# Conditioned residual stack of per-sample channel mixes and fixed grouped convolutions

A Trainium2 kernel in raw Bass, and a series of changes to it. Each change is traced through the code, then its result is given.

The kernel applies four layers to each of B samples: layers 0 and 2 mix all channels with a matrix built per sample from softmax attention, and layers 1 and 3 are grouped convolutions written as matmuls over time phases. Values and weights are split into a high and a low float32r part, and tensor accumulates three products per term in the eight banks of `ps`. Every engine runs the same software pipeline, in which tensor's step i handles layers 0 and 1 of sample i, layer 2 of sample i-1 and layer 3 of sample i-2; steps -1 to 2 and the last four are unrolled around a `Fori` loop. Scalar writes the high parts (vector those of the input), vector and gpsimd the low parts, and sync moves inputs, mixing matrices (through `scratch`) and outputs. Counting semaphores such as `mm`, `low_set`, `m_set`, `phases_set`, `moved` and `out_done` order each producer before its reader and each reader before the next write.

## The inputs

The reference program's inputs, by name, type and shape:

~~~text
x: float32 [128, 128, 2048]
cond_128: float32 [128, 128]
fside_S_0: float32 [128]
L0_cond_W0: float32 [128, 128]
L0_cond_b0: float32 [128]
L0_cond_W1: float32 [128, 128]
L0_cond_b1: float32 [128]
L0_cond_W2: float32 [128, 8]
L0_cond_b2: float32 [8]
L0_cond_weight: float32 [8, 128, 128, 1]
L0_cond_bias_k: float32 [8, 128]
L1_cond_weight: float32 [128, 32, 9]
L1_cond_c_weight: float32 [128, 128]
L2_cond_W0: float32 [128, 128]
L2_cond_b0: float32 [128]
L2_cond_W1: float32 [128, 128]
L2_cond_b1: float32 [128]
L2_cond_W2: float32 [128, 8]
L2_cond_b2: float32 [8]
L2_cond_weight: float32 [8, 128, 128, 1]
L2_cond_bias_k: float32 [8, 128]
L3_cond_weight: float32 [128, 32, 9]
L3_cond_c_weight: float32 [128, 128]
~~~

## The kernel

This version passes the check below.

~~~python
import concourse.bass as bass
from concourse import mybir
from contextlib import ExitStack
def build_cond_resid(nc, x, small, mix_w, mix_b, conv_w, consts, scratch, out):
    fp32 = mybir.dt.float32
    f32r = mybir.dt.float32r
    ALU = mybir.AluOpType
    ACT = mybir.ActivationFunctionType
    AX_X = mybir.AxisListType.X
    B, C, T = x.shape
    PH = 4
    G = 4
    CG = C // G
    N = T // PH
    OFF = 3
    K = mix_b.shape[0]
    NL = 4
    HALO = N + 2
    SHIFTS = OFF * PH
    HIGH, LOW = 0, 1
    MIXES, CONVS = (0, 2), (1, 3)
    FIRST = 5 * 128 + 4 + 4 * K
    COLUMN, WIDTH = (0, 1, G + 1, G + 2), (1, G, 1, G)
    ctx = ExitStack()
    with ctx:
        def sb(name, shape, dt=fp32):
            return ctx.enter_context(nc.sbuf_tensor(name, shape, dt))
        def sem(name):
            return ctx.enter_context(nc.semaphore(name))
        x_t = sb("x_t", [128, G, N])
        xp = sb("xp", [128, 2, G, N], f32r)
        y1 = sb("y1", [128, 2, PH, HALO], f32r)
        y2 = sb("y2", [128, 2, G, N], f32r)
        y3 = sb("y3", [128, 2, PH, HALO], f32r)
        o_ph = sb("o_ph", [128, G, N])
        o_t = sb("o_t", [128, T])
        mix_sb = {l: sb(f"mix_sb{l}", [128, C, K + 1]) for l in MIXES}
        prod = {l: sb(f"prod{l}", [128, C, K + 1]) for l in MIXES}
        m_sum = {l: sb(f"m_sum{l}", [128, C]) for l in MIXES}
        m_raw = {l: sb(f"m_raw{l}", [128, G, C]) for l in MIXES}
        m_parts = {l: sb(f"m_parts{l}", [128, 2, G, C], f32r) for l in MIXES}
        bias = [sb(f"bias{l}", [128, WIDTH[l]]) for l in range(NL)]
        conv_raw = {l: sb(f"conv_raw{l}", [128, SHIFTS * 128]) for l in CONVS}
        conv_parts = {l: sb(f"conv_parts{l}", [128, 2, SHIFTS, 128], f32r) for l in CONVS}
        bias_table = sb("bias_table", [128, B, sum(WIDTH)])
        att_table = sb("att_table", [128, B, len(MIXES), K + 1])
        ps = ctx.enter_context(nc.psum_tensor("ps", [128, 8, N], fp32))
        consts_sb = sb("consts_sb", [128, 160])
        ident = consts_sb[:, 0:128]
        ident_g = consts_sb[:, 128:160]
        def flat(tile, pattern):
            return tile[:].rearrange(f"lane {pattern} -> lane ({pattern})")
        room = sb("room", [128, small.shape[1]])
        taken = [0]
        def part_of(shape):
            width = 1
            for n in shape[1:]:
                width *= n
            first = taken[0]
            taken[0] += width
            view = room[0:shape[0], first:first + width]
            names = "abcd"[:len(shape) - 1]
            return view if len(shape) == 2 else view.rearrange(
                f"p ({' '.join(names)}) -> p {' '.join(names)}", **dict(zip(names, shape[1:])))
        emb_sb = part_of([128, B])
        mlp_w_sb = part_of([128, 4, 128])
        mlp_b_sb = part_of([128, 4])
        w2_sb = part_of([128, 2, K])
        b2_sb = part_of([128, 2, K])
        assert taken[0] == FIRST
        ctx_w_sb = part_of([128, 2, G, 128])
        side_sb = part_of([128, G])
        assert taken[0] == small.shape[1]
        mix_b_sb = sb("mix_b_sb", [K, 2, 128])
        hidden0 = sb("hidden0", [128, 2, B])
        hidden1 = sb("hidden1", [128, 2, B])
        att_sb = sb("att_sb", [128, 2, K])
        att_t = sb("att_t", [K, 2, B])
        logits = sb("logits", [128, 2, K])
        expo = sb("expo", [128, 2, K])
        top, neg_max, total, inv = (sb(n, [128, 2]) for n in ("top", "neg_max", "total", "inv"))
        spare = sb("spare", [128, 1])
        first_in, ctx_in, mix_b_in = sem("first_in"), sem("ctx_in"), sem("mix_b_in")
        mix_in = {l: sem(f"mix_in{l}") for l in MIXES}
        conv_in = {l: sem(f"conv_in{l}") for l in CONVS}
        hid0_mm, ctx_mm, hid1_mm = sem("hid0_mm"), sem("ctx_mm"), sem("hid1_mm")
        logit_mm, att_mm, att_t_mm, mix_b_mm = sem("logit_mm"), sem("att_mm"), sem("att_t_mm"), sem("mix_b_mm")
        hid0_set, hid1_set, expo_set = sem("hid0_set"), sem("hid1_set"), sem("expo_set")
        conv_high_set, mix_b_read = sem("conv_high_set"), sem("mix_b_read")
        table_act, table_dve = sem("table_act"), sem("table_dve")
        dve_chain = sem("dve_chain")
        logits_set, ctx_read, att_set = sem("logits_set"), sem("ctx_read"), sem("att_set")
        att_t_set = sem("att_t_set")
        conv_ident_set, conv_set = sem("conv_ident_set"), sem("conv_set")
        scaled = {l: sem(f"scaled{l}") for l in MIXES}
        summed = {l: sem(f"summed{l}") for l in MIXES}
        stored = {l: sem(f"stored{l}") for l in MIXES}
        spare_set, ones_set, zeros_set = sem("spare_set"), sem("ones_set"), sem("zeros_set")
        x_in = sem("x_in")
        m_in = {l: sem(f"m_in{l}") for l in (0, 2)}
        out_done = sem("out_done")
        mm = [sem(f"mm{l}") for l in range(NL)]
        x_high_set, x_low_set = sem("x_high_set"), sem("x_low_set")
        high_set = [sem(f"high_set{l}") for l in range(3)]
        low_set = [sem(f"low_set{l}") for l in range(3)]
        phases_set = sem("phases_set")
        moved = sem("moved")
        out_act, out_dve = sem("out_act"), sem("out_dve")
        m_high_set = {l: sem(f"m_high_set{l}") for l in (0, 2)}
        m_set = {l: sem(f"m_set{l}") for l in (0, 2)}
        bias_set = [sem(f"bias_set{l}") for l in range(NL)]
        def steps(step):
            for i in range(-1, 3):
                step(i, False)
        def last_steps(step):
            for i in range(B - 2, B + 2):
                step(i, False)
        def has(i, inner, lag):
            return inner or 0 <= i - lag < B
        def nth(j, k):
            return 4 * j + k + 1
        def is_last(i):
            return i - 2 == B - 1
        def by_phase(q):
            return ps[:, q, :].rearrange("c (m p) -> c p m", p=PH)
        MOVES = (("act", "act", "dve", "dve"),) * G
        def moves(e):
            return [(g, p) for g in range(G) for p in range(PH) if MOVES[g][p] == e]
        def block(g, p):
            return (o_t[CG * g:CG * (g + 1), :].rearrange("c (n p) -> c p n", p=PH)[:, p, :],
                    o_ph[CG * p:CG * (p + 1), g, :])
        def last_out(g, p):
            return flat(x_t, "g n")[CG * g:CG * (g + 1), :].rearrange("c (n p) -> c p n", p=PH)[:, p, :]
        def segment(part, q):
            return y1[:, part, :, 1 + q * (N // PH):1 + (q + 1) * (N // PH)]
        blk = ctx.enter_context(nc.Block())
        @blk.sync
        def _(sp):
            def load_x(j):
                for q in range(G):
                    sp.dma_start(x_t[CG * q:CG * (q + 1)],
                                 x[j].rearrange("(g c) (q n) -> q c g n", g=G, q=G)[q]).then_inc(x_in, 16)
            def store_matrix(layer, j):
                sp.wait_ge(summed[layer], j + 1)
                sp.dma_start(scratch[layer // 2][bass.ds(j, 1)].rearrange("s c o -> (s c) o"), m_sum[layer][:]).then_inc(stored[layer], 16)
            def load_matrix(layer, j, first):
                if not first and layer == 0:
                    sp.wait_ge(m_set[layer], j)
                sp.wait_ge(stored[layer], 16 * (j + 1))
                if not first and layer == 2:
                    sp.wait_ge(m_set[layer], j)
                for q in range(G):
                    sp.dma_start(m_raw[layer][CG * q:CG * (q + 1)],
                                 scratch[layer // 2][bass.ds(j, 1)].rearrange("s (g c) o -> (s c) g o", g=G)).then_inc(m_in[layer], 16)
            sp.dma_start(room[:, 0:FIRST], small[:, 0:FIRST]).then_inc(first_in, 16)
            sp.dma_start(consts_sb[:], consts).then_inc(first_in, 16)
            load_x(0)
            sp.dma_start(conv_raw[1][:], conv_w[0]).then_inc(conv_in[1], 16)
            sp.dma_start(mix_sb[0][:], mix_w[0]).then_inc(mix_in[0], 16)
            sp.dma_start(mix_b_sb[:], mix_b).then_inc(mix_b_in, 16)
            sp.dma_start(room[:, FIRST:], small[:, FIRST:]).then_inc(ctx_in, 16)
            sp.dma_start(mix_sb[2][:], mix_w[1]).then_inc(mix_in[2], 16)
            sp.dma_start(conv_raw[3][:], conv_w[1]).then_inc(conv_in[3], 16)
            store_matrix(0, 0)
            def step(i, inner):
                if has(i, inner, -1):
                    load_matrix(0, i + 1, not inner and i == -1)
                if has(i, inner, 0):
                    load_matrix(2, i, not inner and i == 0)
                if has(i, inner, -2):
                    store_matrix(0, i + 2)
                if has(i, inner, -1):
                    store_matrix(2, i + 1)
                if has(i, inner, -2):
                    sp.wait_ge(x_low_set, 4 * (i + 2))
                    load_x(i + 2)
                if has(i, inner, 2) and (inner or not is_last(i)):
                    sp.wait_ge(moved, G * PH * (i - 1))
                    sp.dma_start(out[i - 2], o_t[:]).then_inc(out_done, 16)
                if not inner and is_last(i):
                    for g in range(G):
                        sp.wait_ge(out_act, 2 * (g + 1))
                        sp.wait_ge(out_dve, 2 * (g + 1))
                        sp.dma_start(out[i - 2][CG * g:CG * (g + 1)],
                                     flat(x_t, "g n")[CG * g:CG * (g + 1)]).then_inc(out_done, 16)
            steps(step)
            with sp.Fori(3, B - 2) as i:
                step(i, True)
            last_steps(step)
            sp.wait_ge(out_done, 16 * (B - 1 + G))
        @blk.tensor
        def _(pe):
            pe.wait_ge(first_in, 32)
            for l in range(2):
                nc.tensor.matmul(ps[:, l, 0:B], mlp_w_sb[:, 2 * l, :], emb_sb, start=True, stop=True).then_inc(hid0_mm, 1)
            for l in range(2):
                pe.wait_ge(hid0_set, l + 1)
                nc.tensor.matmul(ps[:, 2 + l, 0:B], mlp_w_sb[:, 2 * l + 1, :], hidden0[:, l, :], start=True, stop=True).then_inc(hid1_mm, 1)
            for l in range(2):
                pe.wait_ge(hid1_set, l + 1)
                nc.tensor.matmul(ps[:, 4 + l, 0:K], hidden1[:, l, :], w2_sb[:, l, :], start=True, stop=True).then_inc(logit_mm, 1)
            for l in range(2):
                pe.wait_ge(att_set, l + 1)
                for k in range(K):
                    last = nc.tensor.matmul(ps[:, 6 - 2 * l + k // 4, k % 4 * B:(k % 4 + 1) * B],
                                            att_sb[:, l, k:k + 1].broadcast_to([128, 128]), ident, start=True, stop=True)
                    if k % 4 == 3:
                        last.then_inc(att_mm, 1)
            for l in range(2):
                nc.tensor.matmul(ps[0:K, l, 0:B], att_sb[:, l, :], ident, start=True, stop=True).then_inc(att_t_mm, 1)
            pe.wait_ge(mix_b_in, 16)
            for l in range(2):
                pe.wait_ge(att_t_set, l + 1)
                nc.tensor.matmul(ps[:, 2 + l, 0:B], mix_b_sb[:, l, :], att_t[:, l, :], start=True, stop=True).then_inc(mix_b_mm, 1)
            pe.wait_ge(ctx_in, 16)
            pe.wait_ge(table_act, 1)
            pe.wait_ge(table_dve, 1)
            for l in range(2):
                for g in range(G):
                    last = nc.tensor.matmul(ps[:, 6 + l, g * B:(g + 1) * B], ctx_w_sb[:, l, g, :], emb_sb, start=True, stop=True)
                last.then_inc(ctx_mm, 1)
            pe.wait_ge(mix_b_read, 2)
            PASSES = ((HIGH, HIGH), (HIGH, LOW), (LOW, HIGH))
            MIX, CONV = G * len(PASSES), SHIFTS * len(PASSES)
            ROUNDS = 2 * (MIX + CONV)
            LAG = 3
            def mix(layer, j, t, k, src, wait_src, wait_bank):
                rows = slice(CG * t, CG * (t + 1))
                g, n = divmod(k, len(PASSES))
                m, a = PASSES[n]
                if t == 0 and k == 0:
                    pe.wait_ge(m_set[layer], j + 1)
                if t == 0 and n == 0:
                    pe.wait_ge(wait_src, nth(j, g))
                if k == 0:
                    wait_bank(t)
                ins = nc.tensor.matmul(ps[:, t, :], m_parts[layer][rows, m, g, :], src[rows, a, g, :],
                                       start=(k == 0), stop=(k == MIX - 1))
                if k == MIX - 1:
                    ins.then_inc(mm[layer], 1)
            def conv(layer, j, t, k, src, wait_src, wait_bank):
                rows = slice(CG * t, CG * (t + 1))
                s, n = divmod(k, len(PASSES))
                p_in, q = divmod(s, OFF)
                w, a = PASSES[n]
                if t == 0 and n == 0 and q == 0:
                    wait_src(p_in)
                if k == 0:
                    wait_bank(t)
                ins = nc.tensor.matmul(ps[:, 4 + t, :], conv_parts[layer][rows, w, PH * q + p_in, :], src[rows, a, p_in, q:q + N],
                                       start=(k == 0), stop=(k == CONV - 1))
                if k == CONV - 1:
                    ins.then_inc(mm[layer], 1)
            def tile_round(i, inner, t, r):
                now, last, before = has(i, inner, 0), has(i, inner, 1), has(i, inner, 2)
                def free0(q):
                    if inner or i >= 2:
                        pe.wait_ge(low_set[2], nth(i - 2, q))
                def free3(g):
                    if last:
                        pe.wait_ge(low_set[1], nth(i - 1, g))
                    elif before:
                        pe.wait_ge(phases_set, nth(i - 3, g))
                def free2(p):
                    if now:
                        pe.wait_ge(low_set[0], nth(i, p))
                    elif last:
                        pe.wait_ge(low_set[2], nth(i - 2, p))
                def free1(g):
                    if before:
                        pe.wait_ge(phases_set, nth(i - 2, g))
                    elif last:
                        pe.wait_ge(low_set[1], nth(i - 1, g))
                def ready3(p):
                    if p == 0 and not inner and i == 2:
                        pe.wait_ge(conv_set, 2)
                    pe.wait_ge(low_set[2], nth(i - 2, p))
                def ready1(p):
                    if p == 0:
                        if not inner and i == 0:
                            pe.wait_ge(zeros_set, 1)
                            pe.wait_ge(conv_set, 1)
                            pe.wait_ge(table_act, 2)
                            pe.wait_ge(table_dve, 2)
                            pe.wait_ge(ctx_read, 2)
                        pe.wait_ge(low_set[0], nth(i, G - 1))
                if r < MIX:
                    if now:
                        mix(0, i, t, r, xp, x_low_set, free0)
                elif r < MIX + CONV:
                    if before:
                        conv(3, i - 2, t, r - MIX, y3, ready3, free3)
                elif r < 2 * MIX + CONV:
                    if last:
                        mix(2, i - 1, t, r - MIX - CONV, y2, low_set[1], free2)
                elif now:
                    conv(1, i, t, r - 2 * MIX - CONV, y1, ready1, free1)
            def step(i, inner):
                for r in range(ROUNDS):
                    for t in range(G):
                        own = r - LAG * t
                        if own >= 0:
                            tile_round(i, inner, t, own)
                        elif inner or i >= 0:
                            tile_round(i - 1, inner, t, own + ROUNDS)
            steps(step)
            with pe.Fori(3, B - 2) as i:
                step(i, True)
            last_steps(step)
        @blk.scalar
        def _(act):
            act.wait_ge(spare_set, 1)
            nc.scalar.activation(spare[:], spare[:], ACT.Gelu)
            act.wait_ge(first_in, 32)
            for l in range(2):
                act.wait_ge(hid0_mm, l + 1)
                nc.scalar.activation(hidden0[:, l, :], ps[:, l, 0:B], ACT.Gelu, bias=mlp_b_sb[:, 2 * l:2 * l + 1]).then_inc(hid0_set, 1)
            for l in range(2):
                act.wait_ge(hid1_mm, l + 1)
                nc.scalar.activation(hidden1[:, l, :], ps[:, 2 + l, 0:B], ACT.Gelu,
                                     bias=mlp_b_sb[:, 2 * l + 1:2 * l + 2]).then_inc(hid1_set, 1)
            for l in range(2):
                act.wait_ge(logits_set, l + 1)
                nc.scalar.activation(expo[:, l, :], logits[:, l, :], ACT.Exp, bias=neg_max[:, l:l + 1],
                                     accum_out=total[:, l:l + 1]).then_inc(expo_set, 1)
            def conv_high_part(layer):
                act.wait_ge(conv_ident_set, layer // 2 + 1)
                nc.scalar.copy(flat(conv_parts[layer], "w s m")[:, 0:SHIFTS * 128], conv_raw[layer][:]).then_inc(conv_high_set, 1)
            conv_high_part(1)
            for l in range(2):
                act.wait_ge(att_mm, 2 * l + 1)
                nc.scalar.copy(att_table[:, :, l, 0:4].rearrange("c j k -> c k j"),
                               ps[:, 6 - 2 * l, :].rearrange("c (k j) -> c k j", k=4)).then_inc(table_act, 1)
            for l in range(2):
                act.wait_ge(mix_b_mm, l + 1)
                nc.scalar.copy(bias_table[:, :, COLUMN[2 * l]], ps[:, 2 + l, 0:B]).then_inc(mix_b_read, 1)
            for l in range(2):
                act.wait_ge(ctx_mm, l + 1)
                for g in range(G):
                    last = nc.scalar.activation(bias_table[:, :, COLUMN[2 * l + 1] + g], ps[:, 6 + l, g * B:(g + 1) * B],
                                                ACT.Identity, bias=side_sb[:, g:g + 1])
                last.then_inc(ctx_read, 1)
            def high(layer, j, k, dst, src, first):
                act.wait_ge(mm[layer], nth(j, k))
                if k == 0:
                    act.wait_ge(bias_set[layer], j + 1)
                    if not first:
                        act.wait_ge(mm[layer + 1], 4 * j)
                nc.scalar.activation(dst, src, ACT.Identity,
                                     bias=bias[layer][:, k % WIDTH[layer]:k % WIDTH[layer] + 1]).then_inc(high_set[layer], 1)
            def matrix_high(layer, j, first):
                act.wait_ge(m_in[layer], 16 * G * (j + 1))
                if not first:
                    act.wait_ge(mm[layer], 4 * j)
                nc.scalar.copy(m_parts[layer][:, HIGH], m_raw[layer][:]).then_inc(m_high_set[layer], 1)
            def step(i, inner):
                now, last, before = has(i, inner, 0), has(i, inner, 1), has(i, inner, 2)
                if last:
                    for g in range(G):
                        high(1, i - 1, g, y2[:, HIGH, g, :], ps[:, 4 + g, :], not inner and i == 1)
                if now:
                    for q in range(G):
                        high(0, i, q, segment(HIGH, q), by_phase(q), not inner and i == 0)
                if has(i, inner, -1):
                    matrix_high(0, i + 1, not inner and i == -1)
                if before:
                    final = not inner and is_last(i)
                    for g in range(G):
                        act.wait_ge(mm[3], nth(i - 2, g))
                        if g == 0:
                            act.wait_ge(bias_set[3], i - 1)
                            if final:
                                act.wait_ge(x_low_set, 4 * B)
                            elif inner or i > 2:
                                act.wait_ge(moved, G * PH * (i - 2))
                        if final:
                            for p in range(2):
                                rows = slice(CG * p, CG * (p + 1))
                                nc.scalar.activation(last_out(g, p), ps[rows, 4 + g, :], ACT.Identity,
                                                     bias=bias[3][rows, g:g + 1]).then_inc(out_act, 1)
                        else:
                            nc.scalar.activation(o_ph[:, g, :], ps[:, 4 + g, :], ACT.Identity,
                                                 bias=bias[3][:, g:g + 1]).then_inc(phases_set, 1)
                if not inner and i == 0:
                    conv_high_part(3)
                if last:
                    for p in range(PH):
                        high(2, i - 1, p, y3[:, HIGH, p, 1:N + 1], ps[:, p, :], not inner and i == 1)
                if now:
                    matrix_high(2, i, not inner and i == 0)
                if before and (inner or not is_last(i)):
                    if inner or i > 2:
                        act.wait_ge(out_done, 16 * (i - 2))
                    act.wait_ge(phases_set, 4 * (i - 1))
                    for g, p in moves("act"):
                        nc.scalar.copy(*block(g, p)).then_inc(moved, 1)
            steps(step)
            with act.Fori(3, B - 2) as i:
                step(i, True)
            last_steps(step)
        @blk.vector
        def _(dve):
            chained = [0]
            def chain(ins):
                chained[0] += 1
                ins.then_inc(dve_chain, 1)
                dve.wait_ge(dve_chain, chained[0])
            def x_high(j, first):
                dve.wait_ge(x_in, 16 * G * (j + 1))
                if not first:
                    dve.wait_ge(mm[0], 4 * j)
                for g in range(G):
                    nc.vector.tensor_copy(xp[:, HIGH, g, :], x_t[:, g, :]).then_inc(x_high_set, 1)
            def conv_identity(layer):
                dve.wait_ge(conv_in[layer], 16)
                shifts = conv_raw[layer][:].rearrange("p (s m) -> p s m", s=SHIFTS)
                for p in range(PH):
                    own = shifts[:, PH + p, CG * p:CG * (p + 1)]
                    last = nc.vector.tensor_tensor(own, own, ident_g, ALU.add)
                last.then_inc(conv_ident_set, 1)
            def conv_low_part(layer):
                dve.wait_ge(conv_high_set, layer // 2 + 1)
                parts = flat(conv_parts[layer], "w s m")
                nc.vector.tensor_tensor(parts[:, SHIFTS * 128:], conv_raw[layer][:], parts[:, 0:SHIFTS * 128].bitcast(fp32),
                                        ALU.subtract).then_inc(conv_set, 1)
            def att_rows(l):
                dve.wait_ge(att_mm, 2 * l + 2)
                nc.vector.tensor_copy(att_table[:, :, l, 4:K].rearrange("c j k -> c k j"),
                                      ps[:, 7 - 2 * l, :].rearrange("c (k j) -> c k j", k=4)).then_inc(table_dve, 1)
            def matrix(layer, j, first):
                l = layer // 2
                if layer == 0:
                    if first:
                        dve.wait_ge(mix_in[layer], 16)
                        dve.wait_ge(ones_set, 1)
                        dve.wait_ge(table_act, l + 1)
                        dve.wait_ge(table_dve, l + 1)
                    else:
                        dve.wait_ge(summed[layer], j)
                    nc.vector.tensor_tensor(prod[layer][:], mix_sb[layer][:],
                                            att_table[:, bass.ds(j, 1), l, :].broadcast_to([128, C, K + 1]),
                                            ALU.mult).then_inc(scaled[layer], 1)
                dve.wait_ge(scaled[layer], j + 1)
                if not first:
                    dve.wait_ge(stored[layer], 16 * j)
                nc.vector.tensor_reduce(m_sum[layer][:], prod[layer][:], AX_X, ALU.add).then_inc(summed[layer], 1)
            dve.wait_ge(first_in, 32)
            x_high(0, True)
            for l in range(2):
                dve.wait_ge(logit_mm, l + 1)
                chain(nc.vector.tensor_tensor(logits[:, l, :], ps[:, 4 + l, 0:K], b2_sb[:, l, :], ALU.add))
                chain(nc.vector.reduce_max(top[:, l:l + 1], logits[:, l, :], AX_X))
                nc.vector.tensor_scalar(neg_max[:, l:l + 1], top[:, l:l + 1], -1.0, None, ALU.mult).then_inc(logits_set, 1)
            for l in range(2):
                dve.wait_ge(expo_set, l + 1)
                chain(nc.vector.reciprocal(inv[:, l:l + 1], total[:, l:l + 1]))
                nc.vector.tensor_scalar(att_sb[:, l, :], expo[:, l, :], inv[:, l:l + 1], None, ALU.mult).then_inc(att_set, 1)
            conv_identity(1)
            att_rows(0)
            matrix(0, 0, True)
            for l in range(2):
                dve.wait_ge(att_t_mm, l + 1)
                nc.vector.tensor_copy(att_t[:, l, :], ps[0:K, l, 0:B]).then_inc(att_t_set, 1)
            att_rows(1)
            conv_low_part(1)
            def low(layer, j, k, dst, src, high):
                dve.wait_ge(high_set[layer], nth(j, k))
                nc.vector.scalar_tensor_tensor(out=dst, in0=src, scalar=bias[layer][:, k % WIDTH[layer]:k % WIDTH[layer] + 1],
                                               in1=high.bitcast(fp32), op0=ALU.add, op1=ALU.subtract).then_inc(low_set[layer], 1)
            def step(i, inner):
                now, last = has(i, inner, 0), has(i, inner, 1)
                if last:
                    for g in range(G):
                        low(1, i - 1, g, y2[:, LOW, g, :], ps[:, 4 + g, :], y2[:, HIGH, g, :])
                if now:
                    for q in range(G):
                        low(0, i, q, segment(LOW, q), by_phase(q), segment(HIGH, q))
                if now and has(i, inner, -1):
                    x_high(i + 1, False)
                if has(i, inner, -2):
                    matrix(0, i + 2, False)
                if has(i, inner, -1):
                    matrix(2, i + 1, not inner and i == -1)
                if not inner and is_last(i):
                    dve.wait_ge(bias_set[3], B)
                    dve.wait_ge(x_low_set, 4 * B)
                    for g in range(G):
                        dve.wait_ge(mm[3], nth(i - 2, g))
                        for p in range(2, PH):
                            rows = slice(CG * p, CG * (p + 1))
                            nc.vector.tensor_scalar(last_out(g, p), ps[rows, 4 + g, :], bias[3][rows, g:g + 1], None,
                                                    ALU.add).then_inc(out_dve, 1)
                if last:
                    for p in range(PH):
                        low(2, i - 1, p, y3[:, LOW, p, 1:N + 1], ps[:, p, :], y3[:, HIGH, p, 1:N + 1])
                if has(i, inner, 2) and (inner or not is_last(i)):
                    if inner or i > 2:
                        dve.wait_ge(out_done, 16 * (i - 2))
                    dve.wait_ge(phases_set, 4 * (i - 1))
                    for g, p in moves("dve"):
                        nc.vector.tensor_copy(*block(g, p)).then_inc(moved, 1)
            steps(step)
            with dve.Fori(3, B - 2) as i:
                step(i, True)
            last_steps(step)
        @blk.gpsimd
        def _(pool):
            nc.gpsimd.memset(spare[:], 0.0).then_inc(spare_set, 1)
            nc.gpsimd.memset(att_table[:, :, :, K:K + 1], 1.0).then_inc(ones_set, 1)
            for beside in (y1, y3):
                last = nc.gpsimd.memset(beside[:, :, :, 0:HALO:HALO - 1].bitcast(fp32), 0.0)
            last.then_inc(zeros_set, 1)
            def conv_identity(layer):
                pool.wait_ge(conv_in[layer], 16)
                shifts = conv_raw[layer][:].rearrange("p (s m) -> p s m", s=SHIFTS)
                for p in range(PH):
                    own = shifts[:, PH + p, CG * p:CG * (p + 1)]
                    last = nc.gpsimd.tensor_tensor(own, own, ident_g, ALU.add)
                last.then_inc(conv_ident_set, 1)
            def conv_low_part(layer):
                pool.wait_ge(conv_high_set, layer // 2 + 1)
                parts = flat(conv_parts[layer], "w s m")
                nc.gpsimd.tensor_tensor(parts[:, SHIFTS * 128:], conv_raw[layer][:], parts[:, 0:SHIFTS * 128].bitcast(fp32),
                                        ALU.subtract).then_inc(conv_set, 1)
            def set_bias(layer, j):
                nc.gpsimd.tensor_copy(bias[layer][:], bias_table[:, bass.ds(j, 1), COLUMN[layer]:COLUMN[layer] + WIDTH[layer]].rearrange("c j g -> c (j g)")).then_inc(bias_set[layer], 1)
            def matrix_low(layer, j):
                pool.wait_ge(m_high_set[layer], j + 1)
                nc.gpsimd.tensor_tensor(m_parts[layer][:, LOW], m_raw[layer][:], m_parts[layer][:, HIGH].bitcast(fp32),
                                        ALU.subtract).then_inc(m_set[layer], 1)
            def scale(j, first):
                if first:
                    pool.wait_ge(mix_in[2], 16)
                    pool.wait_ge(ones_set, 1)
                    pool.wait_ge(table_act, 2)
                    pool.wait_ge(table_dve, 2)
                else:
                    pool.wait_ge(summed[2], j)
                nc.gpsimd.tensor_tensor(prod[2][:], mix_sb[2][:],
                                        att_table[:, bass.ds(j, 1), 1, :].broadcast_to([128, C, K + 1]),
                                        ALU.mult).then_inc(scaled[2], 1)
            def x_low(j):
                for g in range(G):
                    pool.wait_ge(x_high_set, nth(j, g))
                    nc.gpsimd.tensor_tensor(xp[:, LOW, g, :], x_t[:, g, :], xp[:, HIGH, g, :].bitcast(fp32),
                                            ALU.subtract).then_inc(x_low_set, 1)
            def step(i, inner):
                now, last, before = has(i, inner, 0), has(i, inner, 1), has(i, inner, 2)
                if now and last:
                    pool.wait_ge(low_set[1], 4 * i)
                    set_bias(1, i)
                if now and (inner or i + 1 < B):
                    pool.wait_ge(low_set[0], 4 * (i + 1))
                    set_bias(0, i + 1)
                if has(i, inner, -1):
                    matrix_low(0, i + 1)
                if not inner and i == 0:
                    conv_low_part(3)
                if now and has(i, inner, -1):
                    x_low(i + 1)
                if now and has(i, inner, -1):
                    scale(i + 1, False)
                if before and (inner or i - 1 < B):
                    pool.wait_ge(phases_set, 4 * (i - 1))
                    set_bias(3, i - 1)
                if now:
                    matrix_low(2, i)
                if last and (inner or i < B):
                    pool.wait_ge(low_set[2], 4 * i)
                    set_bias(2, i)
            pool.wait_ge(first_in, 32)
            x_low(0)
            pool.wait_ge(mix_b_read, 2)
            pool.wait_ge(ctx_read, 2)
            for layer in range(NL):
                set_bias(layer, 0)
            conv_identity(3)
            scale(0, True)
            steps(step)
            with pool.Fori(3, B - 2) as i:
                step(i, True)
            last_steps(step)
def kernel(x, cond_128, fside_S_0, **weights):
    import numpy as np
    import concourse.bacc as bacc
    from concourse.bass_utils import run_bass_kernel_spmd
    dense, conv = ("L0_cond_", "L2_cond_"), ("L1_cond_", "L3_cond_")
    w = {name: np.asarray(a) for name, a in weights.items()}
    x, cond, side = np.asarray(x), np.asarray(cond_128), np.asarray(fside_S_0)
    B, C, T = x.shape
    K = w["L0_cond_bias_k"].shape[0]
    G, PH, SHIFTS = 4, 4, 12
    CG = C // G
    TAPS = w["L1_cond_weight"].shape[2]
    def by_phases(a):
        a = a.reshape(*a.shape[:-1], G, 1, CG)
        return np.broadcast_to(a, (*a.shape[:-2], PH, CG)).reshape(*a.shape[:-2], PH * CG)
    def by_shifts(taps):
        t = np.zeros((G, CG, SHIFTS, PH, CG), taps.dtype)
        v = taps.reshape(G, CG, CG, TAPS)
        for s in range(SHIFTS):
            for p_out in range(PH):
                if 0 <= s - p_out < TAPS:
                    t[:, :, s, p_out, :] = v[:, :, :, s - p_out].transpose(0, 2, 1)
        return t.reshape(G * CG, SHIFTS * PH * CG)
    consts = np.zeros((128, 160), np.float32)
    consts[:, 0:128] = np.eye(128)
    consts[:, 128:160] = np.arange(128)[:, None] % CG == np.arange(CG)
    def mixing(a):
        return np.concatenate([a[..., 0].transpose(2, 1, 0), np.eye(C, dtype=a.dtype)[:, :, None]], axis=2)
    small = [
        cond.T,
        np.stack([w[p + n] for p in dense for n in ("W0", "W1")], axis=1),
        np.stack([w[p + n] for p in dense for n in ("b0", "b1")], axis=1),
        np.stack([w[p + "W2"] for p in dense], axis=1),
        np.broadcast_to(np.stack([w[p + "b2"] for p in dense]), (128, 2, K)),
        np.stack([by_phases(w[p + "c_weight"].T) for p in conv], axis=1),
        by_phases(side).T,
    ]
    arrays = {
        "x": x,
        "small": np.concatenate([a.reshape(128, -1) for a in small], axis=1),
        "mix_w": np.stack([mixing(w[p + "weight"]) for p in dense]),
        "mix_b": np.stack([w[p + "bias_k"] for p in dense], axis=1),
        "conv_w": np.stack([by_shifts(w[p + "weight"]) for p in conv]),
        "consts": consts,
    }
    arrays = {name: np.ascontiguousarray(a) for name, a in arrays.items()}
    nc = bacc.Bacc("TRN2", target_bir_lowering=False, num_devices=1)
    aps = {name: nc.dram_tensor(name, a.shape, mybir.dt.from_np(a.dtype), kind="ExternalInput").ap()
           for name, a in arrays.items()}
    scratch = nc.dram_tensor("mixed", (2, B, C, C), mybir.dt.float32, kind="Internal").ap()
    out = nc.dram_tensor("out", (B, C, T), mybir.dt.float32, kind="ExternalOutput").ap()
    build_cond_resid(nc, scratch=scratch, out=out, **aps)
    r = run_bass_kernel_spmd(nc, [arrays], core_ids=[0])
    return r.results[0]["out"]
~~~

## The check

Each version is built for the chip and then run in the instruction-level simulator with its race detector on. The run must end, and the outputs must be finite and agree with the reference within bounds. A version can fail by a data race (a PSUM bank conflict among them), a semaphore race, a deadlock, NaN or inf, wrong values, a read of memory that it has not written, or a refusal by the build. The simulator fills memory that was never written with NaN and refuses most reads of bytes that still belong to an earlier tile.

## Change 1, to the kernel above

~~~diff
--- before.py
+++ after.py
@@ -123,7 +123,8 @@
             return i - 2 == B - 1
         def by_phase(q):
             return ps[:, q, :].rearrange("c (m p) -> c p m", p=PH)
-        MOVES = (("act", "act", "dve", "dve"),) * G
+        MOVES = (("act", "dve", "dve", "pool"), ("act", "dve", "pool", "pool"),
+                 ("act", "dve", "dve", "pool"), ("act", "dve", "pool", "pool"))
         def moves(e):
             return [(g, p) for g in range(G) for p in range(PH) if MOVES[g][p] == e]
         def block(g, p):
@@ -429,17 +430,16 @@
                                       ps[:, 7 - 2 * l, :].rearrange("c (k j) -> c k j", k=4)).then_inc(table_dve, 1)
             def matrix(layer, j, first):
                 l = layer // 2
-                if layer == 0:
-                    if first:
-                        dve.wait_ge(mix_in[layer], 16)
-                        dve.wait_ge(ones_set, 1)
-                        dve.wait_ge(table_act, l + 1)
-                        dve.wait_ge(table_dve, l + 1)
-                    else:
-                        dve.wait_ge(summed[layer], j)
-                    nc.vector.tensor_tensor(prod[layer][:], mix_sb[layer][:],
-                                            att_table[:, bass.ds(j, 1), l, :].broadcast_to([128, C, K + 1]),
-                                            ALU.mult).then_inc(scaled[layer], 1)
+                if first:
+                    dve.wait_ge(mix_in[layer], 16)
+                    dve.wait_ge(ones_set, 1)
+                    dve.wait_ge(table_act, l + 1)
+                    dve.wait_ge(table_dve, l + 1)
+                if not first:
+                    dve.wait_ge(summed[layer], j)
+                nc.vector.tensor_tensor(prod[layer][:], mix_sb[layer][:],
+                                        att_table[:, bass.ds(j, 1), l, :].broadcast_to([128, C, K + 1]),
+                                        ALU.mult).then_inc(scaled[layer], 1)
                 dve.wait_ge(scaled[layer], j + 1)
                 if not first:
                     dve.wait_ge(stored[layer], 16 * j)
@@ -528,17 +528,6 @@
                 pool.wait_ge(m_high_set[layer], j + 1)
                 nc.gpsimd.tensor_tensor(m_parts[layer][:, LOW], m_raw[layer][:], m_parts[layer][:, HIGH].bitcast(fp32),
                                         ALU.subtract).then_inc(m_set[layer], 1)
-            def scale(j, first):
-                if first:
-                    pool.wait_ge(mix_in[2], 16)
-                    pool.wait_ge(ones_set, 1)
-                    pool.wait_ge(table_act, 2)
-                    pool.wait_ge(table_dve, 2)
-                else:
-                    pool.wait_ge(summed[2], j)
-                nc.gpsimd.tensor_tensor(prod[2][:], mix_sb[2][:],
-                                        att_table[:, bass.ds(j, 1), 1, :].broadcast_to([128, C, K + 1]),
-                                        ALU.mult).then_inc(scaled[2], 1)
             def x_low(j):
                 for g in range(G):
                     pool.wait_ge(x_high_set, nth(j, g))
@@ -558,16 +547,21 @@
                     conv_low_part(3)
                 if now and has(i, inner, -1):
                     x_low(i + 1)
-                if now and has(i, inner, -1):
-                    scale(i + 1, False)
                 if before and (inner or i - 1 < B):
                     pool.wait_ge(phases_set, 4 * (i - 1))
                     set_bias(3, i - 1)
-                if now:
-                    matrix_low(2, i)
+                if before and (inner or not is_last(i)):
+                    if inner or i > 2:
+                        pool.wait_ge(out_done, 16 * (i - 2))
+                    pool.wait_ge(phases_set, 4 * (i - 1))
                 if last and (inner or i < B):
                     pool.wait_ge(low_set[2], 4 * i)
                     set_bias(2, i)
+                if before and (inner or not is_last(i)):
+                    for g, p in moves("pool"):
+                        nc.gpsimd.tensor_copy(*block(g, p)).then_inc(moved, 1)
+                if now:
+                    matrix_low(2, i)
             pool.wait_ge(first_in, 32)
             x_low(0)
             pool.wait_ge(mix_b_read, 2)
@@ -575,7 +569,6 @@
             for layer in range(NL):
                 set_bias(layer, 0)
             conv_identity(3)
-            scale(0, True)
             steps(step)
             with pool.Fori(3, B - 2) as i:
                 step(i, True)
~~~

This change spreads the `block` copies over the scalar, vector and gpsimd engines, moves layer 2's scaling into `matrix` on vector, and puts gpsimd's copies ahead of `matrix_low(2, i)`. Two things are to be checked: whether `moved` reaches each awaited count only when all three engines have finished that sample's copies, and whether gpsimd's waits before `matrix_low(2, i)` can be met without that step's `m_set[2]` increment.

The new `MOVES` gives scalar 4, vector 6 and gpsimd 6 copies, 16 per sample. Each engine awaits `out_done` at `16 * (i - 2)` before copying sample i-2, and sync stores sample i-3 only once `moved` is 16(i-2). No copy is counted early, so each threshold means all sixteen.

Ahead of `matrix_low(2, i)` gpsimd awaits `out_done`, `phases_set` at 4(i-1) and `low_set[2]` at 4i. The last needs `mix(2, i - 1)`, which awaits `m_set[2]` at i, supplied a step earlier. No circle forms.

After those waits come `set_bias(2, i)` and the copies. `set_bias(2, i)` reads `bias_table` on 128 partitions, core 6 taking 96-111. The first copy, block (0, 3), fills `o_t` partitions 0-31 from `o_ph` partitions 96-127, so core 0 reads 96-111. The Trainium skill (GPSIMD Engine Reference) says a core starts the next Pool instruction once its own share is done, and gives each core one read port. gpsimd never awaits `bias_set[2]` between the two, so in step 2 two cores read core 6's slice unordered: a race.

Verdict: it fails with a data race.

Result: the version failed with a data race.

~~~text
RaceCondition: Serialization hazard (Pool instruction with Q7 core 6 reading SBUF partitions 96-111 then Pool instruction with Q7 core 0 reading SBUF partitions 96-111): the earlier instruction is Pool instruction #48 and engine Pool is only synchronized with Pool instructions through #39 when the current instruction issues; two Q7 cores both reading, or both writing, the same 16 SBUF partitions at the same time can corrupt data and hang the Pool engine (seen on trn2 hardware). Make the Pool engine wait for the earlier instruction's completion before it issues the current one.
Earlier instruction:
I-3716 :  PL TensorCopy wait:S[low_set2]>=8 out=[dt.float32@bias2_set:[[1, 128], [1, 1]]] in=[dt.float32@bias_table_set+25:[[1280, 128], [1, 1]]]  update:S[bias_set2]++1
Current instruction:
[cut]
~~~

## Change 2, to the kernel above

~~~diff
--- before.py
+++ after.py
@@ -33,6 +33,7 @@
         y2 = sb("y2", [128, 2, G, N], f32r)
         y3 = sb("y3", [128, 2, PH, HALO], f32r)
         o_ph = sb("o_ph", [128, G, N])
+        o_ch = sb("o_ch", [128, PH, N])
         o_t = sb("o_t", [128, T])
         mix_sb = {l: sb(f"mix_sb{l}", [128, C, K + 1]) for l in MIXES}
         prod = {l: sb(f"prod{l}", [128, C, K + 1]) for l in MIXES}
@@ -98,6 +99,7 @@
         spare_set, ones_set, zeros_set = sem("spare_set"), sem("ones_set"), sem("zeros_set")
         x_in = sem("x_in")
         m_in = {l: sem(f"m_in{l}") for l in (0, 2)}
+        shuffled = [sem(f"shuffled{p}") for p in range(PH)]
         out_done = sem("out_done")
         mm = [sem(f"mm{l}") for l in range(NL)]
         x_high_set, x_low_set = sem("x_high_set"), sem("x_low_set")
@@ -531,7 +533,6 @@
             def scale(j, first):
                 if first:
                     pool.wait_ge(mix_in[2], 16)
-                    pool.wait_ge(ones_set, 1)
                     pool.wait_ge(table_act, 2)
                     pool.wait_ge(table_dve, 2)
                 else:
@@ -558,8 +559,8 @@
                     conv_low_part(3)
                 if now and has(i, inner, -1):
                     x_low(i + 1)
-                if now and has(i, inner, -1):
-                    scale(i + 1, False)
+                if has(i, inner, -1):
+                    scale(i + 1, not inner and i == -1)
                 if before and (inner or i - 1 < B):
                     pool.wait_ge(phases_set, 4 * (i - 1))
                     set_bias(3, i - 1)
@@ -575,7 +576,6 @@
             for layer in range(NL):
                 set_bias(layer, 0)
             conv_identity(3)
-            scale(0, True)
             steps(step)
             with pool.Fori(3, B - 2) as i:
                 step(i, True)
~~~

This change allocates `o_ch` and the `shuffled` semaphores, drops the `ones_set` wait from `scale`, and issues `scale(0, True)` inside the first step, after `matrix_low(0, 0)`. Two things are to be checked: whether the memset of `att_table`'s last column is ordered before gpsimd's `scale` reads it, and whether everything gpsimd awaits before `scale(0, True)` can occur without `scaled[2]`.

The memset of `att_table[:, :, :, K:K + 1]` raises `ones_set`, which vector awaits in `matrix(0, 0, True)`. That product leads to `summed[0]`, to `stored[0]`, to the four loads behind `m_in[0]`, and to scalar's copy that raises `m_high_set[0]`. gpsimd awaits `m_high_set[0]` at 1 in `matrix_low(0, 0)`, which stands ahead of `scale(0, True)`. The chain puts the memset's completion before the read, and `table_act` and `table_dve` at 2 cover the other columns.

Up to its product in `scale(0, True)` gpsimd awaits `first_in`, `x_high_set`, `mix_b_read`, `ctx_read`, `conv_in[3]`, `m_high_set[0]`, `mix_in[2]`, `table_act` and `table_dve`. Sync issues the input loads before `store_matrix(0, 0)`. Vector first stops on `scaled[2]` in step -1, in layer 2's `matrix`, after its prologue has raised `summed[0]` to 1. Sync stops at `store_matrix(2, 0)`, after issuing the `m_in[0]` loads. So nothing on that list needs `scaled[2]`.

Later calls still follow `summed[2]`. No instruction touches `o_ch` or `shuffled`; with N at most 512 the buffers stay under 190 KiB of a partition's usable 208.

Verdict: it passes the check.

Result: the version passed the check.

## Change 3, on top of change 2

~~~diff
--- before.py
+++ after.py
@@ -33,7 +33,6 @@
         y2 = sb("y2", [128, 2, G, N], f32r)
         y3 = sb("y3", [128, 2, PH, HALO], f32r)
         o_ph = sb("o_ph", [128, G, N])
-        o_ch = sb("o_ch", [128, PH, N])
         o_t = sb("o_t", [128, T])
         mix_sb = {l: sb(f"mix_sb{l}", [128, C, K + 1]) for l in MIXES}
         prod = {l: sb(f"prod{l}", [128, C, K + 1]) for l in MIXES}
@@ -99,7 +98,6 @@
         spare_set, ones_set, zeros_set = sem("spare_set"), sem("ones_set"), sem("zeros_set")
         x_in = sem("x_in")
         m_in = {l: sem(f"m_in{l}") for l in (0, 2)}
-        shuffled = [sem(f"shuffled{p}") for p in range(PH)]
         out_done = sem("out_done")
         mm = [sem(f"mm{l}") for l in range(NL)]
         x_high_set, x_low_set = sem("x_high_set"), sem("x_low_set")
@@ -564,11 +562,17 @@
                 if before and (inner or i - 1 < B):
                     pool.wait_ge(phases_set, 4 * (i - 1))
                     set_bias(3, i - 1)
-                if now:
-                    matrix_low(2, i)
                 if last and (inner or i < B):
                     pool.wait_ge(low_set[2], 4 * i)
                     set_bias(2, i)
+                if before and (inner or not is_last(i)):
+                    if inner or i > 2:
+                        pool.wait_ge(out_done, 16 * (i - 2))
+                    pool.wait_ge(phases_set, 4 * (i - 1))
+                    for g, p in moves("pool"):
+                        nc.gpsimd.tensor_copy(*block(g, p)).then_inc(moved["pool"], 1)
+                if now:
+                    matrix_low(2, i)
             pool.wait_ge(first_in, 32)
             x_low(0)
             pool.wait_ge(mix_b_read, 2)
~~~

This change removes `o_ch` and `shuffled`, adds `out_done` and `phases_set` waits and a loop of `block` copies to gpsimd's step, and places `matrix_low(2, i)` after them. Two things are to be checked: whether every evaluation of `moved["pool"]` meets an object that can be so indexed, and whether the waits now ahead of `matrix_low(2, i)` can be met without that step's `m_set[2]` increment.

`moved` is still the single object from `sem("moved")`, and `moved["pool"]` stands only in the body of `for g, p in moves("pool")`. `MOVES` is `(("act", "act", "dve", "dve"),) * G`, so `moves("pool")` selects none of the sixteen pairs. The body is evaluated zero times, in the unrolled steps and in the `Fori` body alike, and scalar and vector still supply 16 increments per sample.

In step i gpsimd awaits `low_set[2]` at 4i, `out_done` at 16(i-2) and `phases_set` at 4(i-1). The first needs `mix(2, i - 1)`, which awaits `m_set[2]` at i, from the step before. Vector, ahead of that `low`, needs `scaled[2]` at i+2, and `scale(i + 1, ...)` already stands earlier in gpsimd's step. The second is the store of sample i-3 in sync's step i-1, behind `load_matrix(2, i - 1, ...)`, which needs `m_set[2]` at i-1. The third needs `conv(3, i - 2)`.

`m_set[2]` at i+1 is awaited by `mix(2, i)` and `load_matrix(2, i + 1, ...)`, both in step i+1, so none of the three waits needs it.

Verdict: it passes the check.

Result: the version passed the check.

## Change 4, on top of change 3

~~~diff
--- before.py
+++ after.py
@@ -429,17 +429,16 @@
                                       ps[:, 7 - 2 * l, :].rearrange("c (k j) -> c k j", k=4)).then_inc(table_dve, 1)
             def matrix(layer, j, first):
                 l = layer // 2
-                if layer == 0:
-                    if first:
-                        dve.wait_ge(mix_in[layer], 16)
-                        dve.wait_ge(ones_set, 1)
-                        dve.wait_ge(table_act, l + 1)
-                        dve.wait_ge(table_dve, l + 1)
-                    else:
-                        dve.wait_ge(summed[layer], j)
-                    nc.vector.tensor_tensor(prod[layer][:], mix_sb[layer][:],
-                                            att_table[:, bass.ds(j, 1), l, :].broadcast_to([128, C, K + 1]),
-                                            ALU.mult).then_inc(scaled[layer], 1)
+                if first:
+                    dve.wait_ge(mix_in[layer], 16)
+                    dve.wait_ge(ones_set, 1)
+                    dve.wait_ge(table_act, l + 1)
+                    dve.wait_ge(table_dve, l + 1)
+                if not first:
+                    dve.wait_ge(summed[layer], j)
+                nc.vector.tensor_tensor(prod[layer][:], mix_sb[layer][:],
+                                        att_table[:, bass.ds(j, 1), l, :].broadcast_to([128, C, K + 1]),
+                                        ALU.mult).then_inc(scaled[layer], 1)
                 dve.wait_ge(scaled[layer], j + 1)
                 if not first:
                     dve.wait_ge(stored[layer], 16 * j)
@@ -528,16 +527,6 @@
                 pool.wait_ge(m_high_set[layer], j + 1)
                 nc.gpsimd.tensor_tensor(m_parts[layer][:, LOW], m_raw[layer][:], m_parts[layer][:, HIGH].bitcast(fp32),
                                         ALU.subtract).then_inc(m_set[layer], 1)
-            def scale(j, first):
-                if first:
-                    pool.wait_ge(mix_in[2], 16)
-                    pool.wait_ge(table_act, 2)
-                    pool.wait_ge(table_dve, 2)
-                else:
-                    pool.wait_ge(summed[2], j)
-                nc.gpsimd.tensor_tensor(prod[2][:], mix_sb[2][:],
-                                        att_table[:, bass.ds(j, 1), 1, :].broadcast_to([128, C, K + 1]),
-                                        ALU.mult).then_inc(scaled[2], 1)
             def x_low(j):
                 for g in range(G):
                     pool.wait_ge(x_high_set, nth(j, g))
@@ -557,20 +546,19 @@
                     conv_low_part(3)
                 if now and has(i, inner, -1):
                     x_low(i + 1)
-                if has(i, inner, -1):
-                    scale(i + 1, not inner and i == -1)
                 if before and (inner or i - 1 < B):
                     pool.wait_ge(phases_set, 4 * (i - 1))
                     set_bias(3, i - 1)
+                if before and (inner or not is_last(i)):
+                    if inner or i > 2:
+                        pool.wait_ge(out_done, 16 * (i - 2))
+                    pool.wait_ge(phases_set, 4 * (i - 1))
                 if last and (inner or i < B):
                     pool.wait_ge(low_set[2], 4 * i)
                     set_bias(2, i)
                 if before and (inner or not is_last(i)):
-                    if inner or i > 2:
-                        pool.wait_ge(out_done, 16 * (i - 2))
-                    pool.wait_ge(phases_set, 4 * (i - 1))
                     for g, p in moves("pool"):
-                        nc.gpsimd.tensor_copy(*block(g, p)).then_inc(moved["pool"], 1)
+                        nc.gpsimd.tensor_copy(*block(g, p)).then_inc(moved, 1)
                 if now:
                     matrix_low(2, i)
             pool.wait_ge(first_in, 32)
~~~

This change moves layer 2's scaling from gpsimd's `scale` into vector's `matrix`, puts gpsimd's `out_done` and `phases_set` waits before `set_bias(2, i)`, and names plain `moved` in the copy loop. Two things are to be checked: whether vector's waits order each write of `prod[2]` after its inputs and the previous reduction, and whether gpsimd's earlier waits can be met without that step's `set_bias(2, i)` or `matrix_low(2, i)`.

In step -1 vector's first `matrix` call for layer 2 awaits `mix_in[2]` at 16, `ones_set` at 1 and, with l equal to 1, `table_act` and `table_dve` at 2. These cover the weights, the column of ones and all attention rows. For j of 1 or more it awaits `summed[2]` at j, raised when reduction j-1 completes, so `prod[2]` has been read before product j overwrites it. With gpsimd's `scale` gone, `scaled[2]` rises once per sample, and reduction j awaits it at j+1.

In step i gpsimd's `out_done` wait is for the store of sample i-3, issued in sync's step i-1. `phases_set` at 4(i-1) comes from scalar's outputs of `conv(3, i - 2)`, issued ahead of its `high(2, i - 1, ...)`. This step's `bias_set[2]` and `m_set[2]` increments are awaited at i+1 by `high(2, i, ...)`, `mix(2, i)` and `load_matrix(2, i + 1, ...)`, all in step i+1. The earlier waits therefore need neither.

`MOVES` names only scalar and vector, so `moves("pool")` is empty and `moved` keeps its 16 per sample.

Verdict: it passes the check.

Result: the version passed the check.

## Change 5, on top of change 3

~~~diff
--- before.py
+++ after.py
@@ -123,7 +123,8 @@
             return i - 2 == B - 1
         def by_phase(q):
             return ps[:, q, :].rearrange("c (m p) -> c p m", p=PH)
-        MOVES = (("act", "act", "dve", "dve"),) * G
+        MOVES = (("act", "dve", "dve", "pool"), ("act", "dve", "pool", "pool"),
+                 ("act", "dve", "dve", "pool"), ("act", "dve", "pool", "pool"))
         def moves(e):
             return [(g, p) for g in range(G) for p in range(PH) if MOVES[g][p] == e]
         def block(g, p):
@@ -429,17 +430,16 @@
                                       ps[:, 7 - 2 * l, :].rearrange("c (k j) -> c k j", k=4)).then_inc(table_dve, 1)
             def matrix(layer, j, first):
                 l = layer // 2
-                if layer == 0:
-                    if first:
-                        dve.wait_ge(mix_in[layer], 16)
-                        dve.wait_ge(ones_set, 1)
-                        dve.wait_ge(table_act, l + 1)
-                        dve.wait_ge(table_dve, l + 1)
-                    else:
-                        dve.wait_ge(summed[layer], j)
-                    nc.vector.tensor_tensor(prod[layer][:], mix_sb[layer][:],
-                                            att_table[:, bass.ds(j, 1), l, :].broadcast_to([128, C, K + 1]),
-                                            ALU.mult).then_inc(scaled[layer], 1)
+                if first:
+                    dve.wait_ge(mix_in[layer], 16)
+                    dve.wait_ge(ones_set, 1)
+                    dve.wait_ge(table_act, l + 1)
+                    dve.wait_ge(table_dve, l + 1)
+                if not first:
+                    dve.wait_ge(summed[layer], j)
+                nc.vector.tensor_tensor(prod[layer][:], mix_sb[layer][:],
+                                        att_table[:, bass.ds(j, 1), l, :].broadcast_to([128, C, K + 1]),
+                                        ALU.mult).then_inc(scaled[layer], 1)
                 dve.wait_ge(scaled[layer], j + 1)
                 if not first:
                     dve.wait_ge(stored[layer], 16 * j)
@@ -528,16 +528,6 @@
                 pool.wait_ge(m_high_set[layer], j + 1)
                 nc.gpsimd.tensor_tensor(m_parts[layer][:, LOW], m_raw[layer][:], m_parts[layer][:, HIGH].bitcast(fp32),
                                         ALU.subtract).then_inc(m_set[layer], 1)
-            def scale(j, first):
-                if first:
-                    pool.wait_ge(mix_in[2], 16)
-                    pool.wait_ge(table_act, 2)
-                    pool.wait_ge(table_dve, 2)
-                else:
-                    pool.wait_ge(summed[2], j)
-                nc.gpsimd.tensor_tensor(prod[2][:], mix_sb[2][:],
-                                        att_table[:, bass.ds(j, 1), 1, :].broadcast_to([128, C, K + 1]),
-                                        ALU.mult).then_inc(scaled[2], 1)
             def x_low(j):
                 for g in range(G):
                     pool.wait_ge(x_high_set, nth(j, g))
@@ -557,20 +547,17 @@
                     conv_low_part(3)
                 if now and has(i, inner, -1):
                     x_low(i + 1)
-                if has(i, inner, -1):
-                    scale(i + 1, not inner and i == -1)
                 if before and (inner or i - 1 < B):
                     pool.wait_ge(phases_set, 4 * (i - 1))
                     set_bias(3, i - 1)
+                if now:
+                    matrix_low(2, i)
                 if last and (inner or i < B):
                     pool.wait_ge(low_set[2], 4 * i)
                     set_bias(2, i)
                 if before and (inner or not is_last(i)):
-                    if inner or i > 2:
-                        pool.wait_ge(out_done, 16 * (i - 2))
-                    pool.wait_ge(phases_set, 4 * (i - 1))
                     for g, p in moves("pool"):
-                        nc.gpsimd.tensor_copy(*block(g, p)).then_inc(moved["pool"], 1)
+                        nc.gpsimd.tensor_copy(*block(g, p)).then_inc(moved, 1)
                 if now:
                     matrix_low(2, i)
             pool.wait_ge(first_in, 32)
~~~

This change assigns some `block` copies to gpsimd, moves layer 2's scaling to vector, removes the waits just before gpsimd's copies, and adds a `matrix_low(2, i)` call before `set_bias(2, i)`. Two things are to be checked: whether gpsimd's writes of `o_t` come after the previous sample's store has read it, and whether `m_set[2]` rises by exactly one per sample, as its waiters count.

In step i gpsimd's copies write `o_t` for sample i-2, while the store of sample i-3 reads `o_t`. Scalar and vector await `out_done` at `16 * (i - 2)` before their copies; gpsimd no longer does. What it still awaits, such as `phases_set` and `low_set[2]`, comes from work that scalar and vector issue ahead of their own `out_done` waits. The copies are unordered against that store, at the latest in step B.

`matrix_low(2, i)` now stands twice in each step with `now`. In step 0 `last` and `before` are false, so the two calls for sample 0 are adjacent. Both await `m_high_set[2]` at 1, which one increment meets, and both write `m_parts[2][:, LOW]`. Per the Trainium skill (GPSIMD Engine Reference), completion holds back only what waits on the semaphore, and gpsimd never awaits `m_set[2]`. The two writes race in step 0, before the `o_t` fault.

The pair alone rewrites equal values, but `m_set[2]` rises by two per sample: `load_matrix(2, 1, ...)`, awaiting 1, can refill `m_raw[2]` under the second call, and `mix(2, 1)` finds its 2 already counted.

Verdict: it fails with a data race.

Result: the version failed with a data race.

~~~text
RaceCondition: Single-core race (core 0)
WRITE(m_parts2) without proper synchronization with prior op WRITE(m_parts2) which is Pool instruction #30, but this WRITE is only synchronized with Pool instructions through #22.
Prior Instruction I-3679 :  PL TensorTensor wait:S[m_high_set2]>=1 out=[dt.float32r@m_parts2_set+512:[[1024, 128], [1, 512]]] in=[dt.float32@m_raw2_set:[[512, 128], [1, 512]], dt.float32@m_parts2_set:[[1024, 128], [1, 512]]] op=AluOpType.subtract  update:S[m_set2]++1
Current Instruction I-3681 :  PL TensorTensor wait:S[m_high_set2]>=1 out=[dt.float32r@m_parts2_set+512:[[1024, 128], [1, 512]]] in=[dt.float32@m_raw2_set:[[512, 128], [1, 512]], dt.float32@m_parts2_set:[[1024, 128], [1, 512]]] op=AluOpType.subtract  update:S[m_set2]++1
~~~

## Change 6, on top of change 3

~~~diff
--- before.py
+++ after.py
@@ -104,7 +104,7 @@
         high_set = [sem(f"high_set{l}") for l in range(3)]
         low_set = [sem(f"low_set{l}") for l in range(3)]
         phases_set = sem("phases_set")
-        moved = sem("moved")
+        moved = {e: sem(f"moved_{e}") for e in ("act", "dve", "pool")}
         out_act, out_dve = sem("out_act"), sem("out_dve")
         m_high_set = {l: sem(f"m_high_set{l}") for l in (0, 2)}
         m_set = {l: sem(f"m_set{l}") for l in (0, 2)}
@@ -123,9 +123,12 @@
             return i - 2 == B - 1
         def by_phase(q):
             return ps[:, q, :].rearrange("c (m p) -> c p m", p=PH)
-        MOVES = (("act", "act", "dve", "dve"),) * G
+        MOVES = (("act", "dve", "dve", "pool"), ("act", "dve", "pool", "pool"),
+                 ("act", "dve", "dve", "pool"), ("act", "dve", "pool", "pool"))
         def moves(e):
             return [(g, p) for g in range(G) for p in range(PH) if MOVES[g][p] == e]
+        def moved_by(e, j):
+            return len(moves(e)) * (j + 1)
         def block(g, p):
             return (o_t[CG * g:CG * (g + 1), :].rearrange("c (n p) -> c p n", p=PH)[:, p, :],
                     o_ph[CG * p:CG * (p + 1), g, :])
@@ -175,7 +178,8 @@
                     sp.wait_ge(x_low_set, 4 * (i + 2))
                     load_x(i + 2)
                 if has(i, inner, 2) and (inner or not is_last(i)):
-                    sp.wait_ge(moved, G * PH * (i - 1))
+                    for e in moved:
+                        sp.wait_ge(moved[e], moved_by(e, i - 2))
                     sp.dma_start(out[i - 2], o_t[:]).then_inc(out_done, 16)
                 if not inner and is_last(i):
                     for g in range(G):
@@ -372,7 +376,8 @@
                             if final:
                                 act.wait_ge(x_low_set, 4 * B)
                             elif inner or i > 2:
-                                act.wait_ge(moved, G * PH * (i - 2))
+                                act.wait_ge(moved["dve"], moved_by("dve", i - 3))
+                                act.wait_ge(moved["pool"], moved_by("pool", i - 3))
                         if final:
                             for p in range(2):
                                 rows = slice(CG * p, CG * (p + 1))
@@ -393,7 +398,7 @@
                         act.wait_ge(out_done, 16 * (i - 2))
                     act.wait_ge(phases_set, 4 * (i - 1))
                     for g, p in moves("act"):
-                        nc.scalar.copy(*block(g, p)).then_inc(moved, 1)
+                        nc.scalar.copy(*block(g, p)).then_inc(moved["act"], 1)
             steps(step)
             with act.Fori(3, B - 2) as i:
                 step(i, True)
@@ -429,17 +434,16 @@
                                       ps[:, 7 - 2 * l, :].rearrange("c (k j) -> c k j", k=4)).then_inc(table_dve, 1)
             def matrix(layer, j, first):
                 l = layer // 2
-                if layer == 0:
-                    if first:
-                        dve.wait_ge(mix_in[layer], 16)
-                        dve.wait_ge(ones_set, 1)
-                        dve.wait_ge(table_act, l + 1)
-                        dve.wait_ge(table_dve, l + 1)
-                    else:
-                        dve.wait_ge(summed[layer], j)
-                    nc.vector.tensor_tensor(prod[layer][:], mix_sb[layer][:],
-                                            att_table[:, bass.ds(j, 1), l, :].broadcast_to([128, C, K + 1]),
-                                            ALU.mult).then_inc(scaled[layer], 1)
+                if first:
+                    dve.wait_ge(mix_in[layer], 16)
+                    dve.wait_ge(ones_set, 1)
+                    dve.wait_ge(table_act, l + 1)
+                    dve.wait_ge(table_dve, l + 1)
+                if not first:
+                    dve.wait_ge(summed[layer], j)
+                nc.vector.tensor_tensor(prod[layer][:], mix_sb[layer][:],
+                                        att_table[:, bass.ds(j, 1), l, :].broadcast_to([128, C, K + 1]),
+                                        ALU.mult).then_inc(scaled[layer], 1)
                 dve.wait_ge(scaled[layer], j + 1)
                 if not first:
                     dve.wait_ge(stored[layer], 16 * j)
@@ -498,7 +502,7 @@
                         dve.wait_ge(out_done, 16 * (i - 2))
                     dve.wait_ge(phases_set, 4 * (i - 1))
                     for g, p in moves("dve"):
-                        nc.vector.tensor_copy(*block(g, p)).then_inc(moved, 1)
+                        nc.vector.tensor_copy(*block(g, p)).then_inc(moved["dve"], 1)
             steps(step)
             with dve.Fori(3, B - 2) as i:
                 step(i, True)
~~~

This change splits `moved` into one semaphore per engine, assigns some `block` copies to gpsimd, and makes vector's `matrix` issue the scaling for layer 2 as well as layer 0. Two things are to be checked: whether scalar's waits on `moved["dve"]` and `moved["pool"]` suffice before `o_ph` is rewritten, and whether `prod[2]` has one writer and `scaled[2]` one increment per sample.

`MOVES` gives scalar 4, vector 6 and gpsimd 6 copies out of `o_ph` per sample. Before rewriting `o_ph` in step i scalar awaits `moved["dve"]` and `moved["pool"]`, each at 6(i-2), which counts all copies through sample i-3. Scalar's own copies stand earlier in its strict FIFO queue than `high(1, i - 1, ...)`, whose `high_set[1]` leads through `low_set[1]` and tensor's `free3` to the `mm[3]` that scalar awaits before the rewrite, so every reader precedes the rewrite.

`prod[2]` is written by vector in `matrix`, which no longer tests for layer 0, and by gpsimd in `scale`, which the diff leaves in place. For sample 0 both fall in step -1. Vector awaits `mix_in[2]`, `ones_set`, `table_act` and `table_dve`. gpsimd awaits `m_high_set[0]`, `mix_in[2]` and the two tables. The chain behind `m_high_set[0]` goes back to vector's first `summed[0]`, issued before its layer 2 product, so neither write waits for the other and they race.

`scaled[2]` also rises by two per sample, so the reduction of sample 0 can start on one increment while the other engine writes, and sample 1's wait at 2 is already met. gpsimd's copies, all six reading partitions of other cores, are a second fault, but begin only in step 2.

Verdict: it fails with a data race.

Result: the version failed with a data race.

~~~text
RaceCondition: Single-core race (core 0)
WRITE(prod2) without proper synchronization with prior op WRITE(prod2) which is DVE instruction #28, but this WRITE is only synchronized with DVE instructions through #24.
Prior Instruction I-3318 : DVE TensorTensor wait:S[table_dve]>=2 out=[dt.float32@prod2_set:[[1152, 128], [1, 1152]]] in=[dt.float32@mix_sb2_set:[[1152, 128], [1, 1152]], dt.float32@att_table_set+9:[[2304, 128], [0, 128], [1, 9]]] op=AluOpType.mult  update:S[scaled2]++1
Current Instruction I-3685 :  PL TensorTensor wait:S[table_dve]>=2 out=[dt.float32@prod2_set:[[1152, 128], [1, 1152]]] in=[dt.float32@mix_sb2_set:[[1152, 128], [1, 1152]], dt.float32@att_table_set+9:[[2304, 128], [0, 128], [1, 9]]] op=AluOpType.mult  update:S[scaled2]++1
~~~
